# Neighbourhood attention and similarity layers followed by a data-selected block loop

A Trainium2 kernel in raw Bass, and a series of changes to it. Each change is traced through the code, then its result is given.

Five engine programs, ordered only by explicit semaphores, carry two 32 by 32 images of 64 channels through group normalisation, neighbourhood attention, similarity mixing and layer normalisation. The products go through the eight PSUM banks of `PS`, and the result is transposed into `H`, two halves of 512 columns. Each engine but gpsimd then loops on a key in `ctl`, which the vector engine's `decide` writes and announces on `decided`. In a feed-forward trip the sync engine loads a record into `stage`, the scalar and vector engines copy it into `w1z` and `live`, and the tensor engine multiplies twice, with a ReLU between. `w_live`, `rest_live`, `pe_z`, `act_z`, `dve_z`, `pe_h` and `h_ready` order these steps by counts derived from the trip's record number or, for `h_ready`, from the register `hv`.

## The inputs

The reference program's inputs, by name, type and shape:

~~~text
x: float32 [2, 32, 32, 64]
L0_conv_w_qkv: float32 [64, 192]
L0_conv_b_qkv: float32 [192]
L0_conv_rpb: float32 [4, 13, 13]
L0_conv_w_proj: float32 [64, 64]
L0_conv_b_proj: float32 [64]
L1_attn_ln_weight: float32 [64]
L1_attn_ln_bias: float32 [64]
L1_ffn_ffn_w1: float32 [33, 19, 64, 256]
L1_ffn_ffn_b1: float32 [33, 19, 256]
L1_ffn_ffn_w2: float32 [33, 19, 256, 64]
L1_ffn_ffn_b2: float32 [33, 19, 64]
L1_ffn_wq: float32 [33, 19, 64, 64]
L1_ffn_wk: float32 [33, 19, 64, 64]
L1_ffn_wv: float32 [33, 19, 64, 64]
L1_ffn_wo: float32 [33, 19, 64, 64]
L1_ffn_attn_mask: bool [33, 19]
L1_ffn_ffn_mask: bool [33, 19]
~~~

## The kernel

This version passes the check below. Parts that the changes do not touch are left out, as marked.

~~~python
import concourse.bass as bass
from concourse import mybir
from concourse.alu_op_type import AluOpType as ALU
from contextlib import ExitStack
F32 = mybir.dt.float32
F32R = mybir.dt.float32r
I32 = mybir.dt.int32
U32 = mybir.dt.uint32
U8 = mybir.dt.uint8
ACT = mybir.ActivationFunctionType
AX = mybir.AxisListType
B, IMG, C = 2, 32, 64
N = IMG * IMG
NT = N // 128
NH, KW = 4, 7
HD = C // NH
RW = 2 * KW - 1
WIN = KW * IMG
OUTSIDE = 1.0e30
NB, NOPS = 33, 19
HID = 256
DEAD = 1000.0
FIRST, REST = {}, {}
# ... lines 24 to 31 left out
REC = {"w1": (0, HID), "w2": (HID, HID + 2 * C), "b1": (HID + 2 * C, HID + 2 * C + 2), "b2": (HID + 2 * C + 2, HID + 2 * C + 3)}
NREC = HID + 2 * C + 3
PAD = IMG
def laid_out(i):
# ... lines 36 to 39 left out
    def put(name, v):
        to, cols = (first, FIRST) if name in FIRST else (rest, REST)
        lo, hi = cols[name]
        to[:v.shape[0], lo:hi] = v.reshape(v.shape[0], hi - lo)
    def diagonal(w):
        w = w.reshape(C, -1, C)
        out = np.zeros((B, C, w.shape[1], B, C), np.float32)
        for b in range(B):
            out[b, :, :, b, :] = w
        return out.reshape(B * C, -1)
# ... lines 50 to 63 left out
    put("qkb", np.tile(i["L0_conv_b_qkv"][:2 * C].reshape(2, C).T, (B, 1)))
# ... lines 65 to 82 left out
def first_row(r):
    return min(max(r - KW // 2, 0), IMG - KW)
ROWS = 8
GROUPS = IMG // ROWS
LANES = ROWS * IMG
def slot(r, kr):
    return kr - r + (KW // 2 if r // ROWS < GROUPS - 1 else KW - 1)
SLOTS = max(slot(r, first_row(r) + KW - 1) for r in range(IMG)) + 1
def key_rows(g):
    for kr in range(IMG):
        qs = [q for q in range(ROWS * g, ROWS * g + ROWS) if first_row(q) <= kr < first_row(q) + KW]
        if qs:
            yield kr, qs[0], len(qs)
def build(nc, x_tok, x_chan, first, rest, rec, rpb, masks, wq, wk, wv, wo, out):
    ctx = ExitStack()
    with ctx:
        def sb(name, shape, dt=F32):
            return ctx.enter_context(nc.sbuf_tensor(name, shape, dt))
        def sem(name):
            return ctx.enter_context(nc.semaphore(name))
        sfirst = sb("sfirst", [128, FIRST["all"][1]])
        srest = sb("srest", [128, REST["all"][1]])
        def kc(name, rows=128):
            t, cols = (sfirst, FIRST) if name in FIRST else (srest, REST)
            lo, hi = cols[name]
            return t[0:rows, lo:hi]
# ... lines 109 to 181 left out
        H = att[:, :]
# ... lines 183 to 186 left out
        PS = ctx.enter_context(nc.psum_tensor("PS", [128, 8 * 512], F32))
        def bank(i, n=1):
            return PS[:, 512 * i:512 * (i + n)]
# ... lines 190 to 195 left out
        pe_hT, pe_row, pe_z, pe_h, pe_oT = sem("pe_hT"), sem("pe_row"), sem("pe_z"), sem("pe_h"), sem("pe_oT")
        pe_aqkv, pe_asc, pe_atr, pe_ao, pe_ay = sem("pe_aqkv"), sem("pe_asc"), sem("pe_atr"), sem("pe_ao"), sem("pe_ay")
        chain, dve_zero, dve_rs = sem("chain"), sem("dve_zero"), sem("dve_rs")
        dve_brow, dve_avg, dve_var, dve_gn, dve_tab, dve_qb = (sem("dve_brow"), sem("dve_avg"), sem("dve_var"),
                                                              sem("dve_gn"), sem("dve_tab"), sem("dve_qb"))
        dve_q, dve_s, dve_v, dve_t, dve_ri, dve_att, dve_t1 = (sem("dve_q"), sem("dve_s"), sem("dve_v"), sem("dve_t"),
                                                               sem("dve_ri"), sem("dve_att"), sem("dve_t1"))
        dve_ve0, dve_ve1, dve_xn, dve_xa, dve_dia, dve_r, dve_xc, dve_y, dve_h0 = (
            sem("dve_ve0"), sem("dve_ve1"), sem("dve_xn"), sem("dve_xa"), sem("dve_dia"), sem("dve_r"), sem("dve_xc"),
            sem("dve_y"), sem("dve_h0"))
        h_ready, decided, w_live, rest_live, dve_z, dve_o = sem("h_ready"), sem("decided"), sem("w_live"), sem("rest_live"), sem("dve_z"), sem("dve_o")
        dve_aqkv, dve_amx, dve_apn, dve_apt, dve_ao = (sem("dve_aqkv"), sem("dve_amx"), sem("dve_apn"), sem("dve_apt"),
                                                       sem("dve_ao"))
        act_sd, act_q, act_k, act_p, act_rb = sem("act_sd"), sem("act_q"), sem("act_k"), sem("act_p"), sem("act_rb")
        act_sqrt, act_xh, act_xa, act_e, act_f, act_us = (sem("act_sqrt"), sem("act_xh"), sem("act_xa"), sem("act_e"),
                                                          sem("act_f"), sem("act_us"))
        act_z, act_ap, act_root = sem("act_z"), sem("act_ap"), sem("act_root")
        pool_xb, pool_d, pool_xn, pool_t1b, pool_t2, pool_h0 = sem("pool_xb"), sem("pool_d"), sem("pool_xn"), sem("pool_t1b"), sem("pool_t2"), sem("pool_h0")
        pool_links, act_v = sem("pool_links"), sem("act_v")
        aw_v = [w.rearrange("s o c d -> (s o) c d") for w in (wq, wk, wv, wo)]
        NQ = 2
        HALF = N // NQ
        def pending(eng, reg):
            k = eng.snap(reg, min_val=0, max_val=4 * NB - 1)
            return k
        def hold(eng, s, value):
            eng.wait_ge(s, value)
            eng.sem_inc(held, 1)
        block = ctx.enter_context(nc.Block())
        @block.sync
        def _(sp):
            sp.dma_start(xchan[:, :], x_chan).then_inc(d_x, 16)
            sp.dma_start(sfirst[:, :], first).then_inc(d_first, 16)
            for h in range(NH):
                src = bass.AP(rpb.tensor, rpb.offset + h * (RW * RW + 2 * PAD) + PAD + (KW - 1) - (IMG - 1),
                              [[1, IMG], [RW, RW], [1, IMG]])
                sp.dma_start(rawbias[IMG * h:IMG * h + IMG, :, :], src).then_inc(d_rpb, 16)
            sp.dma_start(srest[:, :], rest).then_inc(d_rest, 16)
            sp.dma_start(xtok[:, :, :, :], x_tok).then_inc(d_xtok, 16)
            sp.dma_start(m8[:, :, :], masks).then_inc(d_mask, 16)
            n = sp.alloc_register("sp_n")
            nf = sp.alloc_register("sp_nf")
            na = sp.alloc_register("sp_na")
            for r in (n, nf, na):
                sp.reg_mov(r, 0)
            key = sp.alloc_register("sp_key")
            sp.wait_ge(decided, 1)
            sp.reg_load(key, ctl[0:1, 0:1])
            with sp.While(lambda: sp.snap(key) < 4 * NB):
                k = pending(sp, key)
                op = sp.value_load(ix8[0:1, 0:1], min_val=0, max_val=NOPS - 1)
                row = sp.snap((k // 4) * NOPS + op, min_val=0, max_val=NB * NOPS - 1)
                with sp.If(k % 2 == 1):
                    sp.wait_ge(pe_ay, sp.snap(na) * NQ + 1)
                    for i in range(4):
                        for b in range(B):
                            sp.dma_start(aw[C * b:C * b + C, i, b, :],
                                         aw_v[i][bass.ds(row, 1), :, :].rearrange("u c d -> (u c) d")).then_inc(d_aw, 16)
                    sp.reg_add(na, na, 1)
                with sp.If((k // 2) % 2 == 1):
                    hold(sp, w_live, sp.snap(nf) + 1)
                    sp.wait_ge(rest_live, sp.snap(nf) + 1)
                    sp.dma_start(stage[:, :], rec[bass.ds(row, 1), :, :].rearrange("u p w -> (u p) w")).then_inc(d_w, 16)
                    sp.reg_add(nf, nf, 1)
                sp.reg_add(n, n, 1)
                hold(sp, decided, sp.snap(n) + 1)
                sp.reg_load(key, ctl[0:1, 0:1])
            for j in range(NQ):
                sp.wait_ge(dve_o, j + 1)
                sp.dma_start(out[:, 4 * j:4 * j + 4, :, :], cen[:, 4 * j:4 * j + 4, :, :]).then_inc(d_out, 16)
            sp.wait_ge(d_out, 16 * NQ)
        @block.gpsimd
        def _(pool):
            made = [0]
            def then(ins):
                made[0] += 1
                ins.then_inc(pool_links, 1)
                pool.wait_ge(pool_links, made[0])
            nc.gpsimd.memset(qbd[C:2 * C, :, 0, :, :], 0.0).then_inc(zeroed, 1)
            pool.wait_ge(zeroed, 1)
            nc.gpsimd.memset(vbd[:, :, :, :], 0.0).then_inc(zeroed, 1)
            pool.wait_ge(zeroed, 2)
            nc.gpsimd.memset(w1z[:, :, :], 0.0)
            nc.gpsimd.memset(aw[:, :, :, :], 0.0)
# ... lines 280 to 285 left out
            nc.gpsimd.tensor_tensor(xtok[:, :, :, :].rearrange("p t b c -> p (t b) c"),
                                    xtok[:, :, :, :].rearrange("p t b c -> p (t b) c"),
                                    brow[:, :].unsqueeze(1).broadcast_to([128, NT * B, C]), ALU.add).then_inc(pool_xb, 1)
            def diagonals(g):
                pool.wait_ge(dve_ri, g + 1)
                if g >= 2:
                    pool.wait_ge(pe_rb, g - 1)
                for b in range(B):
                    ins = nc.gpsimd.tensor_tensor(
                        dinv[:, g % 2, b, :, :],
                        kc("eye32").unsqueeze(1).broadcast_to([128, ROWS, IMG]),
                        prinv[:, ROWS * g:ROWS * g + ROWS, b].unsqueeze(2).broadcast_to([128, ROWS, IMG]), ALU.mult)
                ins.then_inc(pool_d, 1)
# ... lines 299 to 328 left out
            nc.gpsimd.tensor_tensor(t1b[:, :, :, :].rearrange("p t b c -> p (t b) c"), t1[:, :, :, :].rearrange("p t b c -> p (t b) c"),
                                    kc("lnb").unsqueeze(1).broadcast_to([128, NT * B, C]), ALU.add).then_inc(pool_t1b, 1)
            wide = [128, NT // 2, C]
            def half(j):
                return slice(4 * j, 4 * j + 4), slice(4 * B * j, 4 * B * j + 4 * B, B)
            def inverse_root(n, cols):
                pool.wait_ge(dve_ve0, n)
                then(nc.gpsimd.tensor_tensor(rstd[:, cols], sd[:, 0, cols], minus_half[:, 0:1].broadcast_to([128, NT // 2]), ALU.pow))
            for j in range(NQ):
                t, cols = half(j)
                inverse_root(2 * j + 1, cols)
                of = y[:, t, 0, :]
                then(nc.gpsimd.tensor_tensor(of, of, mv[:, cols, 0].unsqueeze(2).broadcast_to(wide), ALU.subtract))
                then(nc.gpsimd.tensor_tensor(of, of, rstd[:, cols].unsqueeze(2).broadcast_to(wide), ALU.mult))
                then(nc.gpsimd.tensor_tensor(of, of, kc("lnw").unsqueeze(1).broadcast_to(wide), ALU.mult))
                nc.gpsimd.tensor_tensor(t2[:, t, 0, :], of, t1b[:, t, 0, :], ALU.add).then_inc(pool_t2, 1)
                inverse_root(2 * j + 2, cols)
                pool.wait_ge(pool_t2, j + 1)
                then(nc.gpsimd.tensor_tensor(of, t2[:, t, 0, :], mv[:, cols, 0].unsqueeze(2).broadcast_to(wide), ALU.subtract))
                nc.gpsimd.tensor_tensor(xn[:, t, 0, :], of, rstd[:, cols].unsqueeze(2).broadcast_to(wide), ALU.mult).then_inc(pool_h0, 1)
        @block.tensor
        def _(pe):
            pe.sem_inc(pe_ay, 1)
            pe.wait_ge(d_first, 16)
            pe.wait_ge(dve_avg, 1)
            nc.tensor.matmul(bank(2)[:, 0:1], kc("pairavg"), gmv[:, 0:1], start=True, stop=True).then_inc(pe_avg, 1)
            pe.wait_ge(dve_avg, 2)
            nc.tensor.matmul(bank(2)[:, 1:2], kc("pairavg"), gtmp[:, 1:2], start=True, stop=True).then_inc(pe_avg, 1)
            for j in range(NQ):
# ... lines 358 to 363 left out
            def values(r):
                for h in range(NH):
                    ins = nc.tensor.matmul(bank(0, 2)[IMG * h:IMG * h + IMG, IMG * r:IMG * r + IMG],
                                           gnT[:, IMG * r:IMG * r + IMG],
                                           wqkv[:, 2, :].rearrange("p (b c) -> p b c", b=B)[:, :, HD * h:HD * h + HD],
                                           start=True, stop=True)
                if r % 16 == 15:
                    ins.then_inc(pe_v, 1)
            RING = (2, 3, 7)
# ... lines 373 to 383 left out
            def norms(g):
                pe.wait_ge(pool_d, g + 1)
                if g >= 1:
                    pe.wait_ge(dve_t1, g)
                    pe.wait_ge(act_rb, g)
                for b in range(B):
                    ins = nc.tensor.matmul(bank(6)[C * b:C * b + C, 0:LANES], kc("vmask")[:, 0:C],
                                           dinv[:, g % 2, b, :, :].rearrange("p r w -> p (r w)"), start=True, stop=True)
                ins.then_inc(pe_rb, 1)
# ... lines 393 to 406 left out
            def project(g):
                pe.wait_ge(dve_att, g + 1)
                pe.wait_ge(act_rb, g + 1)
                for t in (2 * g, 2 * g + 1):
                    ins = nc.tensor.matmul(bank(6)[:, LANES + 128 * (t % 2):LANES + 128 * (t % 2) + 128],
                                           att[:, 128 * t:128 * t + 128], wpr, start=True, stop=True)
                ins.then_inc(pe_pr, 1)
# ... lines 414 to 427 left out
            for r in range(IMG // 2):
                values(r)
            pe.wait_ge(zeroed, 2)
            pe.wait_ge(dve_zero, 1)
            pe.wait_ge(dve_gn, NQ)
# ... lines 433 to 487 left out
            def row_norms(b, j):
                pe.wait_ge(dve_dia, NQ * b + j + 1)
                if b == 1:
                    pe.wait_ge(act_e, B * NT)
                nc.tensor.matmul(bank(2 * b + j), kc("ones"), dia[:, 4 * j:4 * j + 4, :].rearrange("p t n -> p (t n)"),
                                 start=True, stop=True).then_inc(pe_rB, 1)
            def gathered(b, m, halves):
                i = NT * b + m
                pe.wait_ge(dve_r, i + 1)
                pe.wait_ge(act_f, i + 1)
                pe.wait_ge(dve_xc, i + 1)
                for j in halves:
                    cols = slice(HALF * j, HALF * j + HALF)
                    row, col = (rr[:, m % 4, cols], ff[:, m % 4, cols]) if b == 0 else (
                        sim1[:, N * m + HALF * j:N * m + HALF * j + HALF], big[:, N * m + HALF * j:N * m + HALF * j + HALF])
                    to = bank(6 - 2 * b + j)
                    nc.tensor.matmul(to[0:C, :], a[:, m, b, :], row, start=m == 0, stop=m == NT - 1)
                    ins = nc.tensor.matmul(to[C:2 * C, :], xc[:, b, m, :], col, start=m == 0, stop=m == NT - 1)
                if b == 0 or m == NT - 1:
                    ins.then_inc(pe_u, 1)
            def to_tokens(b, j, to):
                pe.wait_ge(act_us, NQ * b + j + 1)
                for t in range(4 * j, 4 * j + 4):
                    ins = nc.tensor.matmul(to[:, C * t:C * t + C], us[:, b, 128 * t:128 * t + 128], kc("fold"),
                                           start=True, stop=True)
                ins.then_inc(pe_y, 1)
# ... lines 514 to 527 left out
                    for j in range(NQ):
                        row_norms(1, j)
            pe.wait_ge(dve_r, NT)
            order = [(0, 0), (0, 1), (1, 0), (0, 2), (0, 3), (1, 1), (0, 4), (0, 5), (1, 2), (0, 6), (0, 7)]
            for j, m in order:
                gathered(1, m, (j,))
                if (j, m) == (1, 0):
                    for half in range(NQ):
                        to_tokens(0, half, bank(0))
            for m in range(3, NT):
                gathered(1, m, (1,))
                if m == 3:
                    to_tokens(1, 0, bank(1))
            to_tokens(1, 1, bank(6))
            for j in range(NQ):
                pe.wait_ge(pool_h0, j + 1)
                pe.wait_ge(dve_h0, j + 1)
                for t in range(4 * j, 4 * j + 4):
# ... lines 546 to 548 left out
            def decide_row(count):
                pe.wait_ge(h_ready, count)
                nc.tensor.transpose(bank(1)[0:1, 0:C], H[0:C, 0:1], ident[0:C, 0:C]).then_inc(pe_row, 1)
            n, nf, na, hv = (pe.alloc_register(f"pe_{s}") for s in ("n", "nf", "na", "hv"))
# ... lines 553 to 555 left out
            key = pe.alloc_register("pe_key")
            pe.wait_ge(decided, 1)
            pe.reg_load(key, ctl[0:1, 0:1])
            with pe.While(lambda: pe.snap(key) < 4 * NB):
                k = pending(pe, key)
                with pe.If(k % 2 == 1):
                    done = pe.snap(na)
                    hold(pe, d_aw, done * (16 * 4 * B) + 16 * 4 * B)
                    pe.wait_ge(h_ready, pe.snap(hv))
                    for i in range(2):
                        for j in range(NQ):
# ... lines 567 to 571 left out
                    ins.then_inc(pe_aqkv, 1)
                    pe.wait_ge(dve_aqkv, done + 1)
                    for u in range(B * NT):
                        b, t = u // NT, u % NT
                        if u:
                            pe.wait_ge(act_ap, done * (B * NT) + u)
                        for j in range(NQ):
                            ins = nc.tensor.matmul(bank(j), aq[C * b:C * b + C, 128 * t:128 * t + 128],
                                                   ak[C * b:C * b + C, HALF * j:HALF * j + HALF], start=True, stop=True)
                        ins.then_inc(pe_asc, 1)
                        pe.wait_ge(dve_apn, done * (B * NT) + u + 1)
                        for kt in range(NT):
                            ins = nc.tensor.transpose(bank(2, 2)[:, 128 * kt:128 * kt + 128],
                                                      ap_[:, 128 * kt:128 * kt + 128], ident)
                        ins.then_inc(pe_atr, 1)
                        pe.wait_ge(dve_apt, done * (B * NT) + u + 1)
                        for kt in range(NT):
                            ins = nc.tensor.matmul(bank(4, 2)[C * b:C * b + C, 128 * t:128 * t + 128],
                                                   av[:, 128 * kt + C * b:128 * kt + C * b + C],
                                                   apt[:, 128 * kt:128 * kt + 128], start=kt == 0, stop=kt == NT - 1)
                        ins.then_inc(pe_ao, 1)
                    pe.wait_ge(dve_ao, done + 1)
                    for j in range(NQ):
                        nc.tensor.matmul(bank(6 + j), aw[:, 3, :, :].rearrange("p b c -> p (b c)"),
# ... lines 596 to 601 left out
                with pe.If((k // 2) % 2 == 1):
                    done = pe.snap(nf)
                    have = pe.snap(hv)
                    pe.wait_ge(w_live, done + 2)
                    for j in range(NQ):
                        pe.wait_ge(h_ready, have + (j - 1))
                        for b in range(B):
                            if (j, b) == (0, 1):
                                hold(pe, rest_live, done + 2)
                            for mc in range(2):
                                nc.tensor.matmul(bank(4 * j + 2 * b + mc), w1z[:, b, 128 * mc:128 * mc + 128],
                                                 H[:, HALF * j:HALF * j + HALF], start=True, stop=True).then_inc(pe_z, 1)
                            if (j, b) == (1, 0):
                                hold(pe, h_ready, have + 1)
                                decide_row(1)
                        pe.wait_ge(act_z, done * 6 + 4 * j + 2)
                        if j == 0:
                            pe.wait_ge(dve_z, done * 2 + 2)
                        for kc_ in range(2):
                            for b in range(B):
                                ins = nc.tensor.matmul(bank(4 * j)[C * b:C * b + C, :], w2l[:, kc_, :], z[:, j, b, kc_, :],
                                                       start=kc_ == 0, stop=kc_ == 1)
                        ins.then_inc(pe_h, 1)
                    pe.reg_add(nf, nf, 1)
                    pe.reg_add(hv, hv, NQ)
# ... lines 627 to 630 left out
            for j in range(NQ):
                pe.wait_ge(h_ready, have + (j - 1))
                for t in range(4 * j, 4 * j + 4):
                    ins = nc.tensor.transpose(bank(2 + j)[:, 128 * (t % 4):128 * (t % 4) + 128],
                                              H[:, 128 * t:128 * t + 128], ident)
                ins.then_inc(pe_oT, 1)
        @block.scalar
        def _(act):
            act.sem_inc(w_live, 1)
            act.wait_ge(zeroed, 3)
            act.wait_ge(d_first, 16)
            def have_table(n, f):
                nc.scalar.activation(warm[:, n:n + 1], kc("pairavg")[:, 0:1], f)
            have_table(0, ACT.Sqrt)
            act.wait_ge(dve_var, 1)
            nc.scalar.activation(gtmp[:, 3:4], gtmp[:, 2:3], ACT.Sqrt).then_inc(act_sd, 1)
            act.wait_ge(dve_qb, 1)
            def queries(j, h):
                rows = slice(IMG // 2 * j, IMG // 2 * (j + 1))
                ins = nc.scalar.activation(qbd[0:C, rows, 0, h, :], bank(4 + j)[0:C, :].rearrange("p (r w) -> p r w", w=IMG),
                                           ACT.Identity, scale=kc("qmask", C)[:, h:h + 1], bias=qbm[0:C, h:h + 1])
                if h == NH - 1:
                    ins.then_inc(act_q, 1)
            def values(c, h):
                if h == 0:
                    act.wait_ge(pe_v, c + 1)
                if (c, h) == (0, 0):
                    act.wait_ge(zeroed, 2)
                part = slice(IMG * h, IMG * h + IMG)
                ins = nc.scalar.activation(vbd[part, 16 * c:16 * c + 16, :, HD * h:HD * h + HD],
# ... lines 661 to 663 left out
            def divisors(g):
                act.wait_ge(pe_rb, g + 1)
                if g >= 2:
                    act.wait_ge(dve_att, g - 1)
                nc.scalar.activation(rbs[:, g % 2, :], bank(6)[:, 0:LANES], ACT.Copy).then_inc(act_rb, 1)
            def high(n):
                act.wait_ge(pe_nT, n + 1)
                j, b = n // B, n % B
                of, cols = bank(b) if j == 0 else bank(7 - b), slice(HALF * j, HALF * j + HALF)
                nc.scalar.activation(xh[:, b, cols], of, ACT.Copy).then_inc(act_xh, 1)
                act.wait_ge(act_xh, n + 1)
                nc.scalar.activation(xa[0:C, b, cols], xh[0:C, b, cols].bitcast(F32), ACT.Copy).then_inc(act_xa, 1)
            act.wait_ge(pe_q, 1)
            for h in range(NH):
# ... lines 678 to 708 left out
            def expsim(b, m):
                i = NT * b + m
                act.wait_ge(pe_sim, i + 1)
                nc.scalar.activation(sims[b][:, N * m:N * m + N], bank(2 + 2 * (i % 2), 2), ACT.Exp, scale=2.0,
                                     accum_out=rsum[:, i:i + 1]).then_inc(act_e, 1)
            def expcol(b, m):
                i = NT * b + m
                act.wait_ge(dve_r, i + 1)
                if b == 0:
                    if m >= 4:
                        act.wait_ge(pe_u, m - 3)
                    to, of = ff[:, m % 4, :], rr[:, m % 4, :]
                else:
                    to, of = big[:, N * m:N * m + N], sim1[:, N * m:N * m + N]
                nc.scalar.activation(to, of, ACT.Exp, accum_out=csum[:, i:i + 1]).then_inc(act_f, 1)
            def take_sums(b, j):
                act.wait_ge(pe_u, NT if b == 0 else NT + j + 1)
                nc.scalar.activation(us[:, b, HALF * j:HALF * j + HALF], bank(6 - 2 * b + j), ACT.Copy).then_inc(act_us, 1)
            def root(n, j):
                act.wait_ge(dve_ve1, n + 1)
                cols = slice(4 * B * j + 1, 4 * B * j + 4 * B, B)
                nc.scalar.activation(sd[:, 1, cols], sd[:, 0, cols], ACT.Sqrt).then_inc(act_sqrt, 1)
            for m in range(NT):
                expsim(0, m)
# ... lines 733 to 753 left out
            key = act.alloc_register("act_key")
            act.wait_ge(decided, 1)
            act.reg_load(key, ctl[0:1, 0:1])
            with act.While(lambda: act.snap(key) < 4 * NB):
                k = pending(act, key)
                with act.If(k % 2 == 1):
                    done = act.snap(na)
                    for u in range(B * NT):
                        act.wait_ge(dve_amx, done * (B * NT) + u + 1)
                        nc.scalar.activation(ap_, bank(0, 2), ACT.Exp, scale=C ** -0.5, bias=am_stat[:, 1:2],
                                             accum_out=am_stat[:, 2:3]).then_inc(act_ap, 1)
                    act.reg_add(na, na, 1)
                with act.If((k // 2) % 2 == 1):
                    done = act.snap(nf)
                    hold(act, d_w, done * 16 + 16)
                    nc.scalar.activation(w1z[0:C, 0, :], stage[0:C, 0:HID], ACT.Copy).then_inc(w_live, 1)
                    hold(act, rest_live, done + 2)
                    for j in range(NQ):
                        for b, mc in ((0, 0), (0, 1), (1, 0), (1, 1))[:2 * j + 2]:
                            act.wait_ge(pe_z, done * 8 + 4 * j + 2 * b + mc + 1)
                            nc.scalar.activation(z[:, j, b, mc, :], bank(4 * j + 2 * b + mc), ACT.Relu,
                                                 bias=b1l[:, mc:mc + 1]).then_inc(act_z, 1)
                    act.reg_add(nf, nf, 1)
                act.reg_add(n, n, 1)
                hold(act, decided, act.snap(n) + 1)
                act.reg_load(key, ctl[0:1, 0:1])
        @block.vector
        def _(dve):
            links = [0]
            def link(ins):
                links[0] += 1
                ins.then_inc(chain, 1)
                dve.wait_ge(chain, links[0])
            v = nc.vector
            dve.sem_inc(rest_live, 1)
            nc.vector.memset(qbd[0:C, :, 1, :, :], 0.0).then_inc(dve_zero, 1)
            dve.wait_ge(d_x, 16)
            for j in range(NQ):
                ins = v.bn_stats(gstat[:, j, :], xchan[:, HALF * j:HALF * j + HALF])
            link(ins)
            v.bn_aggr(gmv[:, :], gstat[:, :, :].rearrange("p j s -> p (j s)")).then_inc(dve_avg, 1)
            dve.wait_ge(pe_avg, 1)
            link(v.tensor_tensor(gtmp[:, 0:1], gmv[:, 0:1], bank(2)[:, 0:1], ALU.subtract))
            link(v.tensor_tensor(gtmp[:, 1:2], gtmp[:, 0:1], gtmp[:, 0:1], ALU.mult))
            dve.wait_ge(dve_avg, 1)
            v.tensor_tensor(gtmp[:, 1:2], gtmp[:, 1:2], gmv[:, 1:2], ALU.add).then_inc(dve_avg, 1)
            dve.wait_ge(d_first, 16)
            v.tensor_scalar(qbm[:, :], kc("qmask"), qkb[:, 0:1], None, ALU.mult).then_inc(dve_qb, 1)
            dve.wait_ge(pe_avg, 2)
            v.tensor_scalar(gtmp[:, 2:3], bank(2)[:, 1:2], 1e-5, None, ALU.add).then_inc(dve_var, 1)
            dve.wait_ge(act_sd, 1)
            link(v.reciprocal(gtmp[:, 4:5], gtmp[:, 3:4]))
            for j in range(NQ):
                v.tensor_scalar(gnT[:, HALF * j:HALF * j + HALF], xchan[:, HALF * j:HALF * j + HALF], bank(2)[:, 0:1],
                                gtmp[:, 4:5], ALU.subtract, ALU.mult).then_inc(dve_gn, 1)
            dve.wait_ge(d_rpb, 16 * NH)
            backwards = bass.AP(rawbias.tensor, rawbias.offset + RW * IMG - 1, [rawbias.ap[0], [-IMG, RW], [-1, IMG]])
# ... lines 811 to 813 left out
            def queries(j, h):
                rows = slice(IMG // 2 * j, IMG // 2 * (j + 1))
                if h == 0:
                    dve.wait_ge(pe_q, j + 1)
                ins = v.tensor_scalar(qbd[C:2 * C, rows, 1, h, :],
                                      bank(4 + j)[C:2 * C, :].rearrange("p (r w) -> p r w", w=IMG),
                                      qkb[C:2 * C, 0:1], kc("qmask")[C:2 * C, NH + h:NH + h + 1], ALU.add, ALU.mult)
                if h == NH - 1:
                    ins.then_inc(dve_q, 1)
            dve.wait_ge(zeroed, 1)
            for h in range(NH):
                queries(0, h)
# ... lines 826 to 855 left out
            def normalise(g):
                dve.wait_ge(pe_pv, g + 1)
                dve.wait_ge(act_rb, g + 1)
                v.tensor_tensor(att[:, LANES * g:LANES * g + LANES], bank(4 + g % 2)[:, 0:LANES], rbs[:, g % 2, :],
                                ALU.mult).then_inc(dve_att, 1)
            def residual(g):
                dve.wait_ge(pe_pr, g + 1)
                dve.wait_ge(pool_xb, 1)
                v.tensor_tensor(t1[:, 2 * g:2 * g + 2, :, :].rearrange("p t b c -> p (t b c)"),
                                bank(6)[:, LANES:LANES + 2 * 128],
                                xtok[:, 2 * g:2 * g + 2, :, :].rearrange("p t b c -> p (t b c)"), ALU.add).then_inc(dve_t1, 1)
            def token_stats(src, cols):
                for t, b in cols:
                    ins = v.bn_stats(bst[:, B * t + b, :], src[:, t, b, :])
                link(ins)
                for t, b in cols:
                    ins = v.bn_aggr(mv[:, B * t + b, :], bst[:, B * t + b, :])
                link(ins)
            def norm1_stats(g):
                dve.wait_ge(dve_t1, g + 1)
                token_stats(t1, [(t, b) for t in (2 * g, 2 * g + 1) for b in range(B)])
                cols = slice(4 * g, 4 * g + 4)
                link(v.tensor_scalar(rs[:, 0, cols], mv[:, cols, 1], 1e-5, None, ALU.add))
                link(v.tensor_scalar(rs[:, 1, cols], rs[:, 0, cols], 1e-24, None, ALU.mult))
                v.scalar_tensor_tensor(rs[:, 1, cols], mv[:, cols, 1], float(C), rs[:, 1, cols], ALU.mult, ALU.max)
                dve.drain()
                dve.sem_inc(dve_rs, 1)
            def low(n):
                j, b = n // B, n % B
                dve.wait_ge(act_xh, n + 1)
                src, cols = bank(b) if j == 0 else bank(7 - b), slice(HALF * j, HALF * j + HALF)
                link(v.tensor_tensor(xl[:, b, cols], src, xh[:, b, cols].bitcast(F32), ALU.subtract))
                v.tensor_copy(xa[C:2 * C, b, cols], xl[C:2 * C, b, cols].bitcast(F32)).then_inc(dve_xa, 1)
# ... lines 889 to 923 left out
            dve.wait_ge(d_mask, 16)
            dve.wait_ge(zeroed, 3)
            link(v.tensor_copy(mf[:, :, :], m8[:, :, :]))
            link(v.scalar_tensor_tensor(mf[0:1, 0, :], mf[0:1, 1, :], 2.0, mf[0:1, 0, :], ALU.mult, ALU.add))
# ... lines 928 to 931 left out
            def inverse_sums(b, j):
                dve.wait_ge(act_e, NT * b + 4 * j + 4)
                if b:
                    dve.wait_ge(pe_rB, NQ * b)
                at = slice(NT * b + 4 * j, NT * b + 4 * j + 4)
                link(v.reciprocal(rinv[:, at], rsum[:, at]))
                v.tensor_tensor(dia[:, 4 * j:4 * j + 4, :], ident.unsqueeze(1).broadcast_to([128, 4, 128]),
                                rinv[:, at].unsqueeze(2).broadcast_to([128, 4, 128]), ALU.mult).then_inc(dve_dia, 1)
            def rows(b, m):
                if b == 0 and m >= 4:
                    dve.wait_ge(pe_u, m - 3)
                of = sims[b][:, N * m:N * m + N]
                v.tensor_tensor(rr[:, m % 4, :] if b == 0 else of, of, bank(2 * b, 2), ALU.mult).then_inc(dve_r, 1)
            def columns(b, m):
                i = NT * b + m
                dve.wait_ge(act_f, i + 1)
                link(v.reciprocal(cinv[:, i:i + 1], csum[:, i:i + 1]))
                v.tensor_scalar(xc[:, b, m, :], a[:, m, b, :], cinv[:, i:i + 1], None, ALU.mult).then_inc(dve_xc, 1)
            for j in range(NQ):
                inverse_sums(0, j)
# ... lines 952 to 960 left out
            columns(0, NT - 1)
            def keep(b, tiles, of):
                n = len(tiles)
                t = slice(tiles[0], tiles[0] + n)
                link(v.scalar_tensor_tensor(y[:, t, b, :], of[:, C * t.start:C * t.stop].rearrange("p (t c) -> p t c", c=C), -0.1,
                                            a[:, t, b, :], ALU.mult, ALU.add))
            def variances(src, b, tiles, eps, signal):
                token_stats(src, [(t, b) for t in tiles])
                cols = slice(B * tiles[0] + b, B * tiles[-1] + b + 1, B)
                v.tensor_scalar(sd[:, 0, cols], mv[:, cols, 1], eps, None, ALU.add).then_inc(signal, 1)
            def half(j):
                return range(4 * j, 4 * j + 4)
            dve.wait_ge(pe_rB, 2 * NQ)
            for m in range(NT):
                rows(1, m)
                if m:
                    columns(1, m - 1)
                if m == 5:
                    dve.wait_ge(pe_y, NQ)
                    keep(0, half(0), bank(0))
                    variances(y, 0, half(0), 1e-6, dve_ve0)
            columns(1, NT - 1)
            dve.wait_ge(pool_t2, 1)
            variances(t2, 0, half(0), 1e-5, dve_ve0)
            keep(0, half(1), bank(0))
            variances(y, 0, half(1), 1e-6, dve_ve0)
            def normed(j, of, n):
                tiles = half(j)
                cols = slice(4 * B * j + 1, 4 * B * j + 4 * B, B)
                dve.wait_ge(pe_y, NQ + j + 1)
                keep(1, tiles, of)
                variances(y, 1, tiles, 1e-6, dve_ve1)
                for t in tiles:
                    ins = v.scalar_tensor_tensor(y[:, t, 1, :], y[:, t, 1, :], mv[:, B * t + 1, 0:1], kc("lnw"), ALU.subtract, ALU.mult)
                dve.wait_ge(act_sqrt, n)
                link(v.reciprocal(rstd[:, cols], sd[:, 1, cols]))
                for t in tiles:
                    ins = v.scalar_tensor_tensor(t2[:, t, 1, :], y[:, t, 1, :], rstd[:, B * t + 1:B * t + 2], t1b[:, t, 1, :],
                                                 ALU.mult, ALU.add)
                link(ins)
                variances(t2, 1, tiles, 1e-5, dve_ve1)
                at = slice(4 * j, 4 * j + 4)
                v.tensor_tensor(y[:, at, 1, :], t2[:, at, 1, :], mv[:, cols, 0].unsqueeze(2).broadcast_to([128, 4, C]), ALU.subtract)
                dve.wait_ge(act_sqrt, n + 1)
                link(v.reciprocal(rstd[:, cols], sd[:, 1, cols]))
                ins = v.tensor_tensor(xn[:, at, 1, :], y[:, at, 1, :], rstd[:, cols].unsqueeze(2).broadcast_to([128, 4, C]), ALU.mult)
                ins.then_inc(dve_h0, 1)
            def decide(row):
                dve.drain()
                v.max(mx8[:, :], row)
                v.tensor_scalar(kcand[0:1, 0, :], kc("step4", 1), keyf[0:1, 0:1], DEAD, ALU.is_le, ALU.mult)
                dve.drain()
                v.max_index(ix8[:, :], mx8[:, :], row)
                dve.drain()
                op = dve.value_load(ix8[0:1, 0:1], min_val=0, max_val=NOPS - 1)
                v.tensor_tensor(kcand[0:1, 1, :], kcand[0:1, 0, :], code[0:1, bass.ds(op * NB, NB)], ALU.add)
                dve.drain()
                v.tensor_reduce(keyf[:, :], kcand[0:1, 1, :], AX.X, ALU.min)
                dve.drain()
                v.tensor_copy(ctl[:, :], keyf[:, :]).then_inc(decided, 1)
                dve.drain()
            dve.wait_ge(pool_t1b, 1)
            normed(0, bank(1), 1)
            dve.wait_ge(pool_t2, 2)
            variances(t2, 0, half(1), 1e-5, dve_ve0)
            dve.wait_ge(pe_hT, 1)
            v.tensor_copy(H[:, 0:HALF], bank(7)).then_inc(h_ready, 1)
            dve.wait_ge(pool_h0, 1)
            decide(xn[0:1, 0, 0, 0:NOPS])
            normed(1, bank(6), 3)
            dve.wait_ge(pe_hT, 2)
            v.tensor_copy(H[:, HALF:2 * HALF], bank(6)).then_inc(h_ready, 1)
            n, nf, na = (dve.alloc_register(f"dve_{s}") for s in ("n", "nf", "na"))
            for r in (n, nf, na):
                dve.reg_mov(r, 0)
            key = dve.alloc_register("dve_key")
            dve.reg_load(key, ctl[0:1, 0:1])
            with dve.While(lambda: dve.snap(key) < 4 * NB):
                k = pending(dve, key)
                with dve.If(k % 2 == 1):
                    done = dve.snap(na)
                    dve.wait_ge(pe_aqkv, done + 1)
                    v.tensor_copy(aq, bank(0, 2))
                    v.tensor_copy(ak, bank(2, 2))
                    v.tensor_copy(av, bank(4, 2)).then_inc(dve_aqkv, 1)
                    for u in range(B * NT):
                        dve.wait_ge(pe_asc, done * (B * NT) + u + 1)
                        v.tensor_reduce(am_stat[:, 0:1], bank(0, 2), AX.X, ALU.max, negate=True)
                        dve.drain()
                        v.tensor_scalar(am_stat[:, 1:2], am_stat[:, 0:1], C ** -0.5, None, ALU.mult).then_inc(dve_amx, 1)
                        dve.wait_ge(act_ap, done * (B * NT) + u + 1)
                        v.reciprocal(am_stat[:, 3:4], am_stat[:, 2:3])
                        dve.drain()
                        v.tensor_scalar(ap_, ap_, am_stat[:, 3:4], None, ALU.mult).then_inc(dve_apn, 1)
                        dve.wait_ge(pe_atr, done * (B * NT) + u + 1)
                        v.tensor_copy(apt, bank(2, 2)).then_inc(dve_apt, 1)
                    dve.wait_ge(pe_ao, done * (B * NT) + B * NT)
                    v.tensor_copy(ao, bank(4, 2)).then_inc(dve_ao, 1)
                    for j in range(NQ):
                        dve.wait_ge(pe_ay, done * NQ + j + 2)
                        v.tensor_copy(H[:, HALF * j:HALF * j + HALF], bank(6 + j)).then_inc(h_ready, 1)
                    dve.reg_add(na, na, 1)
                with dve.If((k // 2) % 2 == 0):
                    hold(dve, pe_row, dve.snap(n) + 1)
                    decide(bank(1)[0:1, 0:NOPS])
                with dve.If((k // 2) % 2 == 1):
                    done = dve.snap(nf)
                    hold(dve, d_w, done * 16 + 16)
                    dve.drain()
                    v.tensor_copy(w1z[C:2 * C, 1, :], stage[C:2 * C, 0:HID])
                    v.tensor_copy(live[:, :], stage[:, HID:]).then_inc(rest_live, 1)
                    dve.drain()
                    for j in range(NQ):
                        if j == 0:
                            for mc in range(2):
                                dve.wait_ge(pe_z, done * 8 + 2 + mc + 1)
                                v.tensor_scalar(z[:, 0, 1, mc, :], bank(2 + mc), b1l[:, mc:mc + 1], 0.0,
                                                ALU.add, ALU.max).then_inc(dve_z, 1)
                        else:
                            hold(dve, pe_row, dve.snap(n) + 1)
                            decide(bank(1)[0:1, 0:NOPS])
                        dve.wait_ge(pe_h, done * NQ + j + 1)
                        v.tensor_scalar(H[:, HALF * j:HALF * j + HALF], bank(4 * j), b2l[:, 0:1], None,
                                        ALU.add).then_inc(h_ready, 1)
                    dve.reg_add(nf, nf, 1)
                dve.reg_add(n, n, 1)
                dve.reg_load(key, ctl[0:1, 0:1])
            for j in range(NQ):
                dve.wait_ge(pe_oT, j + 1)
                v.tensor_tensor(cen[:, 4 * j:4 * j + 4, :, :].rearrange("p t b c -> p (t b c)"), bank(2 + j),
                                t2[:, 4 * j:4 * j + 4, :, :].rearrange("p t b c -> p (t b c)"), ALU.add).then_inc(dve_o, 1)
def kernel(**inputs):
    import numpy as _np
# ... lines 1094 to 1098 left out
    for name, v in laid_out({k: _np.asarray(v) for k, v in inputs.items()}).items():
        v = _np.ascontiguousarray(v)
        arrays[f"in_{name}_dram"] = v
        args.append(nc.dram_tensor(f"in_{name}_dram", v.shape, _mybir.dt.from_np(v.dtype), kind="ExternalInput").ap())
    args.append(nc.dram_tensor("out_dram", (128, NT, B, C), F32, kind="ExternalOutput").ap())
# ... lines 1104 to 1107 left out
~~~

## The check

Each version is built for the chip and then run in the instruction-level simulator with its race detector on. The run must end, and the outputs must be finite and agree with the reference within bounds. A version can fail by a data race (a PSUM bank conflict among them), a semaphore race, a deadlock, NaN or inf, wrong values, a read of memory that it has not written, or a refusal by the build. The simulator fills memory that was never written with NaN and refuses most reads of bytes that still belong to an earlier tile.

## Change 1, to the kernel above

~~~diff
--- before.py
+++ after.py
@@ -203,7 +203,7 @@
         dve_ve0, dve_ve1, dve_xn, dve_xa, dve_dia, dve_r, dve_xc, dve_y, dve_h0 = (
             sem("dve_ve0"), sem("dve_ve1"), sem("dve_xn"), sem("dve_xa"), sem("dve_dia"), sem("dve_r"), sem("dve_xc"),
             sem("dve_y"), sem("dve_h0"))
-        h_ready, decided, w_live, rest_live, dve_z, dve_o = sem("h_ready"), sem("decided"), sem("w_live"), sem("rest_live"), sem("dve_z"), sem("dve_o")
+        h_ready, decided, w_live, dve_z, dve_o = sem("h_ready"), sem("decided"), sem("w_live"), sem("dve_z"), sem("dve_o")
         dve_aqkv, dve_amx, dve_apn, dve_apt, dve_ao = (sem("dve_aqkv"), sem("dve_amx"), sem("dve_apn"), sem("dve_apt"),
                                                        sem("dve_ao"))
         act_sd, act_q, act_k, act_p, act_rb = sem("act_sd"), sem("act_q"), sem("act_k"), sem("act_p"), sem("act_rb")
@@ -253,8 +253,7 @@
                                          aw_v[i][bass.ds(row, 1), :, :].rearrange("u c d -> (u c) d")).then_inc(d_aw, 16)
                     sp.reg_add(na, na, 1)
                 with sp.If((k // 2) % 2 == 1):
-                    hold(sp, w_live, sp.snap(nf) + 1)
-                    sp.wait_ge(rest_live, sp.snap(nf) + 1)
+                    sp.wait_ge(w_live, sp.snap(nf) + 1)
                     sp.dma_start(stage[:, :], rec[bass.ds(row, 1), :, :].rearrange("u p w -> (u p) w")).then_inc(d_w, 16)
                     sp.reg_add(nf, nf, 1)
                 sp.reg_add(n, n, 1)
@@ -606,8 +605,6 @@
                     for j in range(NQ):
                         pe.wait_ge(h_ready, have + (j - 1))
                         for b in range(B):
-                            if (j, b) == (0, 1):
-                                hold(pe, rest_live, done + 2)
                             for mc in range(2):
                                 nc.tensor.matmul(bank(4 * j + 2 * b + mc), w1z[:, b, 128 * mc:128 * mc + 128],
                                                  H[:, HALF * j:HALF * j + HALF], start=True, stop=True).then_inc(pe_z, 1)
@@ -636,8 +633,6 @@
                 ins.then_inc(pe_oT, 1)
         @block.scalar
         def _(act):
-            act.sem_inc(w_live, 1)
-            act.wait_ge(zeroed, 3)
             act.wait_ge(d_first, 16)
             def have_table(n, f):
                 nc.scalar.activation(warm[:, n:n + 1], kc("pairavg")[:, 0:1], f)
@@ -765,9 +760,7 @@
                     act.reg_add(na, na, 1)
                 with act.If((k // 2) % 2 == 1):
                     done = act.snap(nf)
-                    hold(act, d_w, done * 16 + 16)
-                    nc.scalar.activation(w1z[0:C, 0, :], stage[0:C, 0:HID], ACT.Copy).then_inc(w_live, 1)
-                    hold(act, rest_live, done + 2)
+                    act.wait_ge(w_live, done + 2)
                     for j in range(NQ):
                         for b, mc in ((0, 0), (0, 1), (1, 0), (1, 1))[:2 * j + 2]:
                             act.wait_ge(pe_z, done * 8 + 4 * j + 2 * b + mc + 1)
@@ -785,7 +778,7 @@
                 ins.then_inc(chain, 1)
                 dve.wait_ge(chain, links[0])
             v = nc.vector
-            dve.sem_inc(rest_live, 1)
+            dve.sem_inc(w_live, 1)
             nc.vector.memset(qbd[0:C, :, 1, :, :], 0.0).then_inc(dve_zero, 1)
             dve.wait_ge(d_x, 16)
             for j in range(NQ):
@@ -990,20 +983,21 @@
                 dve.wait_ge(pe_y, NQ + j + 1)
                 keep(1, tiles, of)
                 variances(y, 1, tiles, 1e-6, dve_ve1)
+                dve.wait_ge(act_sqrt, n)
+                link(v.reciprocal(rstd[:, cols], sd[:, 1, cols]))
                 for t in tiles:
                     ins = v.scalar_tensor_tensor(y[:, t, 1, :], y[:, t, 1, :], mv[:, B * t + 1, 0:1], kc("lnw"), ALU.subtract, ALU.mult)
-                dve.wait_ge(act_sqrt, n)
-                link(v.reciprocal(rstd[:, cols], sd[:, 1, cols]))
+                link(ins)
                 for t in tiles:
                     ins = v.scalar_tensor_tensor(t2[:, t, 1, :], y[:, t, 1, :], rstd[:, B * t + 1:B * t + 2], t1b[:, t, 1, :],
                                                  ALU.mult, ALU.add)
                 link(ins)
                 variances(t2, 1, tiles, 1e-5, dve_ve1)
-                at = slice(4 * j, 4 * j + 4)
-                v.tensor_tensor(y[:, at, 1, :], t2[:, at, 1, :], mv[:, cols, 0].unsqueeze(2).broadcast_to([128, 4, C]), ALU.subtract)
                 dve.wait_ge(act_sqrt, n + 1)
                 link(v.reciprocal(rstd[:, cols], sd[:, 1, cols]))
-                ins = v.tensor_tensor(xn[:, at, 1, :], y[:, at, 1, :], rstd[:, cols].unsqueeze(2).broadcast_to([128, 4, C]), ALU.mult)
+                for t in tiles:
+                    ins = v.tensor_scalar(xn[:, t, 1, :], t2[:, t, 1, :], mv[:, B * t + 1, 0:1], rstd[:, B * t + 1:B * t + 2],
+                                          ALU.subtract, ALU.mult)
                 ins.then_inc(dve_h0, 1)
             def decide(row):
                 dve.drain()
@@ -1020,13 +1014,13 @@
                 v.tensor_copy(ctl[:, :], keyf[:, :]).then_inc(decided, 1)
                 dve.drain()
             dve.wait_ge(pool_t1b, 1)
+            dve.wait_ge(pool_h0, 1)
+            decide(xn[0:1, 0, 0, 0:NOPS])
             normed(0, bank(1), 1)
             dve.wait_ge(pool_t2, 2)
             variances(t2, 0, half(1), 1e-5, dve_ve0)
             dve.wait_ge(pe_hT, 1)
             v.tensor_copy(H[:, 0:HALF], bank(7)).then_inc(h_ready, 1)
-            dve.wait_ge(pool_h0, 1)
-            decide(xn[0:1, 0, 0, 0:NOPS])
             normed(1, bank(6), 3)
             dve.wait_ge(pe_hT, 2)
             v.tensor_copy(H[:, HALF:2 * HALF], bank(6)).then_inc(h_ready, 1)
@@ -1067,8 +1061,9 @@
                     done = dve.snap(nf)
                     hold(dve, d_w, done * 16 + 16)
                     dve.drain()
-                    v.tensor_copy(w1z[C:2 * C, 1, :], stage[C:2 * C, 0:HID])
-                    v.tensor_copy(live[:, :], stage[:, HID:]).then_inc(rest_live, 1)
+                    for b in range(B):
+                        v.tensor_copy(w1z[C * b:C * b + C, b, :], stage[C * b:C * b + C, 0:HID])
+                    v.tensor_copy(live[:, :], stage[:, HID:]).then_inc(w_live, 1)
                     dve.drain()
                     for j in range(NQ):
                         if j == 0:
~~~

The change drops rest_live, gives the vector engine all copies out of stage under w_live, removes the scalar engine's startup increment and zeroed wait, reworks normed, and moves the first decide before normed(0). Two things are to be checked: whether w_live at done + 2 implies that w1z and live are written, and whether pool_h0 reaches 1 without needing vector work placed after that wait.

`w_live` starts at 1 from `dve.sem_inc(w_live, 1)` alone. Each record adds one, on the copy into `live`, which follows the two copies into `w1z` on the same engine. The Trainium skill (PSUM — Partial Sum Buffer) states that the vector queue is strict FIFO and that an attached increment fires on completion, so `done + 2` covers all three copies. The tensor and scalar engines wait for it before reading, and the sync engine's `nf + 1` means that earlier records have left `stage`. The old weights are free by then: the vector engine has passed both `pe_h` waits of the previous record, which follow that record's six `act_z` increments. `dve.wait_ge(zeroed, 3)` precedes the copies, and the scalar engine no longer writes `w1z`.

On gpsimd, `pool_h0` at 1 needs `inverse_root` at counts 1 and 2, so `dve_ve0` at 2. The vector engine raises it at `m == 5` and again after `dve.wait_ge(pool_t2, 1)`, both ahead of the moved wait. Inside `normed`, `rstd`, `y` and `t2` are each closed by a `link` before the next loop reads them.

Verdict: it passes the check.

Result: the version passed the check.

## Change 2, to the kernel above

~~~diff
--- before.py
+++ after.py
@@ -209,6 +209,7 @@
         act_sd, act_q, act_k, act_p, act_rb = sem("act_sd"), sem("act_q"), sem("act_k"), sem("act_p"), sem("act_rb")
         act_sqrt, act_xh, act_xa, act_e, act_f, act_us = (sem("act_sqrt"), sem("act_xh"), sem("act_xa"), sem("act_e"),
                                                           sem("act_f"), sem("act_us"))
+        ffn_done = sem("ffn_done")
         act_z, act_ap, act_root = sem("act_z"), sem("act_ap"), sem("act_root")
         pool_xb, pool_d, pool_xn, pool_t1b, pool_t2, pool_h0 = sem("pool_xb"), sem("pool_d"), sem("pool_xn"), sem("pool_t1b"), sem("pool_t2"), sem("pool_h0")
         pool_links, act_v = sem("pool_links"), sem("act_v")
@@ -253,8 +254,7 @@
                                          aw_v[i][bass.ds(row, 1), :, :].rearrange("u c d -> (u c) d")).then_inc(d_aw, 16)
                     sp.reg_add(na, na, 1)
                 with sp.If((k // 2) % 2 == 1):
-                    hold(sp, w_live, sp.snap(nf) + 1)
-                    sp.wait_ge(rest_live, sp.snap(nf) + 1)
+                    sp.wait_ge(w_live, sp.snap(nf) + 1)
                     sp.dma_start(stage[:, :], rec[bass.ds(row, 1), :, :].rearrange("u p w -> (u p) w")).then_inc(d_w, 16)
                     sp.reg_add(nf, nf, 1)
                 sp.reg_add(n, n, 1)
@@ -606,8 +606,6 @@
                     for j in range(NQ):
                         pe.wait_ge(h_ready, have + (j - 1))
                         for b in range(B):
-                            if (j, b) == (0, 1):
-                                hold(pe, rest_live, done + 2)
                             for mc in range(2):
                                 nc.tensor.matmul(bank(4 * j + 2 * b + mc), w1z[:, b, 128 * mc:128 * mc + 128],
                                                  H[:, HALF * j:HALF * j + HALF], start=True, stop=True).then_inc(pe_z, 1)
@@ -766,8 +764,11 @@
                 with act.If((k // 2) % 2 == 1):
                     done = act.snap(nf)
                     hold(act, d_w, done * 16 + 16)
-                    nc.scalar.activation(w1z[0:C, 0, :], stage[0:C, 0:HID], ACT.Copy).then_inc(w_live, 1)
-                    hold(act, rest_live, done + 2)
+                    hold(act, ffn_done, done + 1)
+                    for b in range(B):
+                        nc.scalar.activation(w1z[C * b:C * b + C, b, :], stage[C * b:C * b + C, 0:HID], ACT.Copy)
+                    nc.scalar.activation(live[:, :], stage[:, HID:], ACT.Copy).then_inc(w_live, 1)
+                    act.drain()
                     for j in range(NQ):
                         for b, mc in ((0, 0), (0, 1), (1, 0), (1, 1))[:2 * j + 2]:
                             act.wait_ge(pe_z, done * 8 + 4 * j + 2 * b + mc + 1)
@@ -785,7 +786,7 @@
                 ins.then_inc(chain, 1)
                 dve.wait_ge(chain, links[0])
             v = nc.vector
-            dve.sem_inc(rest_live, 1)
+            dve.sem_inc(ffn_done, 1)
             nc.vector.memset(qbd[0:C, :, 1, :, :], 0.0).then_inc(dve_zero, 1)
             dve.wait_ge(d_x, 16)
             for j in range(NQ):
@@ -1065,11 +1066,7 @@
                     decide(bank(1)[0:1, 0:NOPS])
                 with dve.If((k // 2) % 2 == 1):
                     done = dve.snap(nf)
-                    hold(dve, d_w, done * 16 + 16)
-                    dve.drain()
-                    v.tensor_copy(w1z[C:2 * C, 1, :], stage[C:2 * C, 0:HID])
-                    v.tensor_copy(live[:, :], stage[:, HID:]).then_inc(rest_live, 1)
-                    dve.drain()
+                    hold(dve, w_live, done + 2)
                     for j in range(NQ):
                         if j == 0:
                             for mc in range(2):
@@ -1082,6 +1079,8 @@
                         dve.wait_ge(pe_h, done * NQ + j + 1)
                         v.tensor_scalar(H[:, HALF * j:HALF * j + HALF], bank(4 * j), b2l[:, 0:1], None,
                                         ALU.add).then_inc(h_ready, 1)
+                    dve.drain()
+                    dve.sem_inc(ffn_done, 1)
                     dve.reg_add(nf, nf, 1)
                 dve.reg_add(n, n, 1)
                 dve.reg_load(key, ctl[0:1, 0:1])
~~~

The change moves all copies from stage into w1z and live to the scalar engine, signals them on w_live, and adds ffn_done, which the vector engine raises after each record. Two things are to be checked: whether ffn_done at done + 1 implies that every reader of the previous w1z and live has finished, and whether w_live at done + 2 covers all three copies for every engine that waits on it.

`ffn_done` starts at 1 and gains one per record, after the vector engine's `dve.drain()`. Ahead of that drain the vector engine waits for the record's second `pe_h` increment, raised by its last `w2l` matmul. Matmuls complete in program order, so the record's eight reads of `w1z` and its reads of `w2l` are over. The tensor engine issued that last group behind the record's sixth `act_z` increment, so the scalar engine's uses of `b1l` are over, and the vector engine's own uses of `b1l` and `b2l` are drained. At `done + 1` no reader of an earlier record is left. For the first record, `act.wait_ge(zeroed, 3)` stands before the copies.

`w_live` starts at 1 and rises with the third copy, into `live`. The scalar queue is strict FIFO, so both `w1z` copies lie ahead of it and `done + 2` covers all three. `pe.wait_ge(w_live, done + 2)` and `hold(dve, w_live, done + 2)` wait for that value, and the scalar engine drains before reading `b1l`. The sync engine's `nf + 1` means that `stage`, read by the scalar engine alone, is free. Nothing waits on `rest_live` any more.

Verdict: it passes the check.

Result: the version passed the check.

## Change 3, to the kernel above

~~~diff
--- before.py
+++ after.py
@@ -253,8 +253,7 @@
                                          aw_v[i][bass.ds(row, 1), :, :].rearrange("u c d -> (u c) d")).then_inc(d_aw, 16)
                     sp.reg_add(na, na, 1)
                 with sp.If((k // 2) % 2 == 1):
-                    hold(sp, w_live, sp.snap(nf) + 1)
-                    sp.wait_ge(rest_live, sp.snap(nf) + 1)
+                    sp.wait_ge(w_live, sp.snap(nf) + 1)
                     sp.dma_start(stage[:, :], rec[bass.ds(row, 1), :, :].rearrange("u p w -> (u p) w")).then_inc(d_w, 16)
                     sp.reg_add(nf, nf, 1)
                 sp.reg_add(n, n, 1)
~~~

The change makes the sync engine wait on w_live alone before it loads the next record into stage, dropping its wait on rest_live and its increment of held. Two things are to be checked: whether the vector engine's reads of stage are ordered before that DMA by the synchronisation that remains, and whether w_live at nf + 1 implies that the scalar engine's read of stage has finished.

In a feed-forward trip the vector engine's two copies out of `stage` stand between two `dve.drain()` calls, and its one call of `decide`, at `j == 1`, comes after them. `decide` raises `decided`, which is 1 before the loop and gains one per trip. The sync engine ends each trip with `sp.reg_add(n, n, 1)` and `hold(sp, decided, sp.snap(n) + 1)`. After its first trip that hold asks for 2, the increment that the vector engine makes in that same trip. The sync engine issues at most one load of `stage` per trip, so its next load follows the drained vector reads. The dropped wait repeated an order that `decided` already gives.

`w_live` starts at 1 from `act.sem_inc(w_live, 1)` and gains one when the scalar engine's copy of `stage[0:C, 0:HID]`, its only read of `stage`, completes. The value `nf + 1` therefore counts `nf` finished reads; for the second record the wait asks for 2. `rest_live` is still raised by the vector engine for the tensor and scalar engines, and no printed line waits on `held`.

Verdict: it passes the check.

Result: the version passed the check.

## Change 4, on top of change 1

~~~diff
--- before.py
+++ after.py
@@ -983,11 +983,10 @@
                 dve.wait_ge(pe_y, NQ + j + 1)
                 keep(1, tiles, of)
                 variances(y, 1, tiles, 1e-6, dve_ve1)
+                for t in tiles:
+                    ins = v.scalar_tensor_tensor(y[:, t, 1, :], y[:, t, 1, :], mv[:, B * t + 1, 0:1], kc("lnw"), ALU.subtract, ALU.mult)
                 dve.wait_ge(act_sqrt, n)
                 link(v.reciprocal(rstd[:, cols], sd[:, 1, cols]))
-                for t in tiles:
-                    ins = v.scalar_tensor_tensor(y[:, t, 1, :], y[:, t, 1, :], mv[:, B * t + 1, 0:1], kc("lnw"), ALU.subtract, ALU.mult)
-                link(ins)
                 for t in tiles:
                     ins = v.scalar_tensor_tensor(t2[:, t, 1, :], y[:, t, 1, :], rstd[:, B * t + 1:B * t + 2], t1b[:, t, 1, :],
                                                  ALU.mult, ALU.add)
~~~

The change moves normed's loop that subtracts the mean and multiplies by lnw ahead of the act_sqrt wait and the reciprocal, and drops the link after that loop. Two things are to be checked: whether the writes of y are complete before the loop that computes t2 reads them, and whether the moved loop reads mv and overwrites y only after token_stats has finished with both.

The four writes of `y[:, t, 1, :]` now stand before `dve.wait_ge(act_sqrt, n)` and `link(v.reciprocal(rstd[:, cols], sd[:, 1, cols]))`. `link` attaches an increment of `chain` to the reciprocal and waits for it, and the reciprocal lies behind those writes in the vector engine's strict FIFO queue. The Trainium skill (VectorE: DVE Perf Modes) reports stale reads between adjacent vector ops with no semaphore, and names a semaphore or one op in between as enough. Here both stand between the last write of `y` and the loop that computes `t2`. The same link also closes `rstd`.

`variances` calls `token_stats`, which links the last `bn_stats` and then the last `bn_aggr`. The first link ends the four reads of `y`, the second the four writes of `mv`, and both come before the moved loop. After them, the op that fills `sd[:, 0, cols]` and the moved loop read `mv` without writing it. On other engines, `root` reads `sd`, while gpsimd works on `y[:, t, 0, :]` and the even columns of `mv`, which belong to image 0.

Verdict: it passes the check.

Result: the version passed the check.

## Change 5, on top of change 1

~~~diff
--- before.py
+++ after.py
@@ -993,11 +993,11 @@
                                                  ALU.mult, ALU.add)
                 link(ins)
                 variances(t2, 1, tiles, 1e-5, dve_ve1)
+                at = slice(4 * j, 4 * j + 4)
+                v.tensor_tensor(y[:, at, 1, :], t2[:, at, 1, :], mv[:, cols, 0].unsqueeze(2).broadcast_to([128, 4, C]), ALU.subtract)
                 dve.wait_ge(act_sqrt, n + 1)
                 link(v.reciprocal(rstd[:, cols], sd[:, 1, cols]))
-                for t in tiles:
-                    ins = v.tensor_scalar(xn[:, t, 1, :], t2[:, t, 1, :], mv[:, B * t + 1, 0:1], rstd[:, B * t + 1:B * t + 2],
-                                          ALU.subtract, ALU.mult)
+                ins = v.tensor_tensor(xn[:, at, 1, :], y[:, at, 1, :], rstd[:, cols].unsqueeze(2).broadcast_to([128, 4, C]), ALU.mult)
                 ins.then_inc(dve_h0, 1)
             def decide(row):
                 dve.drain()
~~~

The change computes image 1's xn in two tensor_tensor steps, storing t2 minus its mean in y before the act_sqrt wait and multiplying by rstd after it. Two things are to be checked: whether the subtraction's write of y is complete before the final multiply reads it, and whether y is overwritten only after the instructions that computed t2 from it have finished.

The subtraction writes `y[:, at, 1, :]`, and the next vector op is the reciprocal inside `link(v.reciprocal(rstd[:, cols], sd[:, 1, cols]))`. `link` waits on `chain` for that reciprocal's completion, and the subtraction lies ahead of it in a strict FIFO queue. One op and one semaphore wait therefore separate the write of `y` from the final multiply, and the same wait covers `rstd`. The `act_sqrt` wait between them needs a `root` that waits on `dve_ve1`, which `variances` raises before the subtraction.

The loop that computes `t2` reads `y` in four ops, and `link(ins)` after it waits for the last. `variances(t2, 1, tiles, 1e-5, dve_ve1)` then reads `t2`, with two more links inside `token_stats`. The overwrite of `y` comes behind all of these. Its inputs are ready: `t2` by the first link, `mv` by the last. For `j` equal to 0, `cols` names columns 1, 3, 5 and 7, the `B * t + 1` of the loop replaced. gpsimd uses image 0's part of `y` only. `dve_h0` rises on the multiply, the last op.

Verdict: it passes the check.

Result: the version passed the check.

## Change 6, on top of change 1

~~~diff
--- before.py
+++ after.py
@@ -633,6 +633,8 @@
                 ins.then_inc(pe_oT, 1)
         @block.scalar
         def _(act):
+            act.sem_inc(w_live, 1)
+            act.wait_ge(zeroed, 3)
             act.wait_ge(d_first, 16)
             def have_table(n, f):
                 nc.scalar.activation(warm[:, n:n + 1], kc("pairavg")[:, 0:1], f)
~~~

The change adds an increment of w_live and a wait for zeroed at 3 to the start of the scalar engine's program. Two things are to be checked: whether w_live at done + 2 still tells the tensor and scalar engines that this record's w1z and live are written, and whether stage is reloaded by the sync engine only after the vector engine has finished reading the previous record.

In the version it starts from, `w_live` begins at 1 from `dve.sem_inc(w_live, 1)`, and each record's copy into `live` adds one. The added `act.sem_inc(w_live, 1)` makes it 2 before any record. In the first record `done` is 0, so `pe.wait_ge(w_live, done + 2)` asks for 2 and passes at once. The other wait before the first matmul is on `h_ready`, whose increments up to there precede the copies in the vector program and speak of `H` alone. The matmul reads `w1z[:, 0, 0:128]`, and nothing orders it after the vector engine's copy into `w1z[0:C, 0, :]`: a data race. The scalar engine's wait passes early too, leaving its `b1l` unordered with the copy into `live`. That fault is met later, since the scalar engine first waits for `pe_z` from this matmul.

The sync engine's `nf + 1` is one short as well: the second record asks for 2, true from the start. `stage` is still safe, because `hold(sp, decided, sp.snap(n) + 1)` needs the `decide` that follows the drained copies. The wait on `zeroed` only delays the scalar engine.

Verdict: it fails with a data race.

Result: the version failed with a data race.

~~~text
RaceCondition: Single-core race (core 0)
READ(w1z) without proper synchronization with prior op WRITE(w1z) which is DVE instruction #413, but this READ is only synchronized with DVE instructions through #411.
Prior Instruction I-2871 : DVE TensorCopy out=[dt.float32@w1z_set:[[512, 64], [1, 256]]] in=[dt.float32@stage_set:[[387, 64], [1, 256]]] 
Current Instruction I-1371 :  PE Matmult wait:S[h_ready]>=R[PE_tmp_1368] out=[dt.float32@PS_set:[[4096, 128], [1, 512]]] in=[dt.float32@att_set:[[1024, 128], [1, 512]], dt.float32@w1z_set:[[512, 128], [1, 128]]] start_tensor_calc=True stop_tensor_calc=True tile_size=(128, 128) tile_position=(0, 0)  update:S[pe_z]++1
~~~
